# A change to a kernel

A Trainium2 kernel in Tile for eight cores. Each change is traced through the code before it is run; then its result is given, and at the end why.

## The inputs

From the reference program:

~~~python
kernel_name = 'mk_sandwich_d1_jaxref_r8_4f4f7a'
_drawn_inputs = setup_float32
def setup_float32(seed: int=0):
    np.random.seed(seed)
    _w = jnp.asarray
    def _L0_attn_setup():
        import jax, jax.numpy as jnp
        import numpy as np
        B, S, D = (4, 128, 128)
        H, M = (16, 64)
        HD = D // H
        key = jax.random.key(0)
        ks = jax.random.split(key, 8)
        return {'query': jax.random.normal(ks[0], (B, S, D), dtype=jnp.float32), 'w_qkv': jax.random.normal(ks[1], (3 * D, D), dtype=jnp.float32) * D ** (-0.5), 'b_qkv': jax.random.normal(ks[2], (3 * D,), dtype=jnp.float32) * 0.02, 'w_out': jax.random.normal(ks[3], (D, D), dtype=jnp.float32) * D ** (-0.5), 'b_out': jax.random.normal(ks[4], (D,), dtype=jnp.float32) * 0.02, 'freq_q': jax.random.normal(ks[5], (H, M, HD), dtype=jnp.float32), 'freq_k': jax.random.normal(ks[6], (H, M, HD), dtype=jnp.float32), 'freq_v': jax.random.normal(ks[7], (H, M, HD), dtype=jnp.float32)}
    _L0_attn_in = _L0_attn_setup()
    def _L0_ffn_setup():
        import jax, jax.numpy as jnp
        import numpy as np
        B, S, H, F, E, K = (2, 128, 128, 256, 8, 2)
        key = jax.random.key(0)
        ks = jax.random.split(key, 5)
        scale_h = 1.0 / np.sqrt(H)
        scale_f = 1.0 / np.sqrt(F)
        return {'inputs': jax.random.normal(ks[0], (B, S, H), dtype=jnp.float32), 'router_w': jax.random.normal(ks[1], (H, E), dtype=jnp.float32) * scale_h, 'w1': jax.random.normal(ks[2], (E, H, F), dtype=jnp.float32) * scale_h, 'w3': jax.random.normal(ks[3], (E, H, F), dtype=jnp.float32) * scale_h, 'w2': jax.random.normal(ks[4], (E, F, H), dtype=jnp.float32) * scale_f}
    _L0_ffn_in = _L0_ffn_setup()
    _d = {'L0_attn_query': _L0_attn_in['query'], 'L0_attn_w_qkv': _L0_attn_in['w_qkv'], 'L0_attn_b_qkv': _L0_attn_in['b_qkv'], 'L0_attn_w_out': _L0_attn_in['w_out'], 'L0_attn_b_out': _L0_attn_in['b_out'], 'L0_attn_freq_q': _L0_attn_in['freq_q'], 'L0_attn_freq_k': _L0_attn_in['freq_k'], 'L0_attn_freq_v': _L0_attn_in['freq_v'], 'L0_ffn_router_w': _L0_ffn_in['router_w'], 'L0_ffn_w1': _L0_ffn_in['w1'], 'L0_ffn_w3': _L0_ffn_in['w3'], 'L0_ffn_w2': _L0_ffn_in['w2']}
    _x0 = _d['L0_attn_query']
    _d['L0_attn_query'] = jax.random.normal(jax.random.fold_in(jax.random.key(0), 1), (8, 512, 128), dtype=_x0.dtype)
    del _x0
    return _d
def setup_float32(seed=0):
    import zlib
    import numpy as np
    out = dict(_drawn_inputs(seed))
    spreads = {}
    factors = {'L0_attn_b_out': 3.857}
    for name, (base, spread) in spreads.items():
        noise = np.random.default_rng([zlib.crc32(name.encode()), seed]).standard_normal(out[name].shape)
        drawn = base * np.exp(spread * noise) if base else spread * noise
        out[name] = jnp.asarray(drawn.astype(out[name].dtype))
    for name, factor in factors.items():
        out[name] = (out[name] * factor).astype(out[name].dtype)
    return out
def setup_inputs():
    return {k: jnp.asarray(v).astype(jnp.bfloat16) for k, v in setup_float32(0).items()}
~~~

## The kernel

This version passes the check below. Lines that stand in the diff are not repeated here, as marked.

~~~python
import numpy as np
import ml_dtypes
from concourse import mybir
from concourse.libnrt import (
    PhysicalAddress,
    get_dma_mask_from_physical,
    logical_to_physical_core_id,
)
F32 = mybir.dt.float32
BF16 = mybir.dt.bfloat16
ALU = mybir.AluOpType
ACTF = mybir.ActivationFunctionType
AX = mybir.AxisListType
POOL = mybir.EngineType.Pool
SP = mybir.EngineType.SP
S, D, H, M, HD, E, FF = 512, 128, 16, 64, 8, 8, 256
EPS = 1e-5
def input_shard_spec():
    return {"L0_attn_query": (("core_a", "core_b", "hbm"), None, None)}
def _constants():
    t = np.arange(S)
    f = np.arange(M)
# ... lines 23 to 49 stand in the diff
        tc.psum_pool(name="ps", bufs=1) as ps,
    ):
        _n = [0]
# ... lines 53 to 347 stand in the diff
~~~

## The check

Each version is built for the chip and then run in the instruction-level simulator with its race detector on. The run must end, and the outputs must be finite and agree with the reference within bounds. A version can fail by a data race, a semaphore race, a deadlock, NaN or inf, wrong values, a read of memory that it has not written, or a refusal by the build. The simulator fills memory that was never written with NaN and refuses most reads of bytes that still belong to an earlier tile. Tile gives a tile its slot at its first write; tiles of one tag take their slots in the order in which the code first writes them, while other ready work may be reordered; a deadlock over slots is found when the kernel is built. The race detector takes semaphore waits and drains, with what follows from them, as order. Queue order serves between TensorE's matmuls and transposes, except in the row-tile case below; on another engine it does not order a compute instruction's write after an earlier compute instruction's read, whatever the distance. It also counts as data races, when nothing orders them, two engines on one PSUM bank and 32-partition quadrant, reads included; two matmuls from different row tiles of one tiling mode into one bank and quadrant; and two Pool instructions in which different Q7 cores both read or both write the same 16 partitions, the cores being counted from each operand's start partition. A wait on an engine's compute instruction covers its earlier compute instructions. Most reads of SBUF or PSUM bytes last written under another tensor's name are refused, padding included.

## Change 1, to the kernel above

~~~diff
--- before.py
+++ after.py
@@ -23,27 +23,22 @@
     ang = 2.0 * np.pi * ((t[:, None] * f[None, :]) % S) / S
     dft = np.concatenate([np.cos(ang), np.sin(ang)], axis=1)
     dft_p = dft.reshape(128, 4, 128)
-    inv = np.ascontiguousarray(dft_p.transpose(2, 1, 0))
+    inv = np.ascontiguousarray(dft_p.transpose(2, 1, 0)).reshape(128, 512)
     blk = (np.arange(128)[:, None] // HD == np.arange(128)[None, :] // HD).astype(np.float32)
-    ident = np.eye(128)
-    center = np.eye(128) - 1.0 / 128
-    e0 = np.zeros((128, 256))
-    e0[0, 0] = 512.0
-    e0[0, 128] = 1.0
-    c32 = np.concatenate([inv.reshape(128, 512), blk, e0[:, 128:]], axis=1).astype(np.float32)
-    c16 = np.concatenate([ident, center, e0], axis=1).astype(ml_dtypes.bfloat16)
-    d16 = inv.reshape(128, 512).astype(ml_dtypes.bfloat16)
-    return dft_p.reshape(128, 512).astype(np.float32), c32, c16, d16
+    c16 = np.concatenate([np.eye(128), np.eye(128) - 1.0 / 128], axis=1).astype(ml_dtypes.bfloat16)
+    return (dft_p.reshape(128, 512).astype(np.float32), blk, inv.astype(np.float32),
+            inv.astype(ml_dtypes.bfloat16), c16)
 def kernel(tc, ins, outs):
     nc = tc.nc
     V, A, P, PE, SY = nc.vector, nc.scalar, nc.gpsimd, nc.tensor, nc.sync
     x_d = ins["L0_attn_query"]
     out_d = outs[0]
-    np_dft, np_c32, np_c16, np_d16 = _constants()
+    np_dft, np_blk, np_d32, np_d16, np_c16 = _constants()
     dft_d = nc.inline_tensor(np_dft, name="k_dft")
-    c32_d = nc.inline_tensor(np_c32, name="k_c32")
+    blk_d = nc.inline_tensor(np_blk, name="k_blk")
+    d32_d = nc.inline_tensor(np_d32, name="k_d32")
+    d16_d = nc.inline_tensor(np_d16, name="k_d16")
     c16_d = nc.inline_tensor(np_c16, name="k_c16")
-    d16_d = nc.inline_tensor(np_d16, name="k_d16")
     with (
         tc.sbuf_pool(name="sb", bufs=1) as sb,
         tc.sbuf_pool(name="work", bufs=4) as wk,
@@ -53,295 +48,394 @@
         def T(shape, dt=F32, name=None):
             _n[0] += 1
             return sb.tile(list(shape), dt, name=name or f"t{_n[0]}")
-        def PS(tag, bufs=3):
+        def PS(tag):
             _n[0] += 1
-            return ps.tile([128, 512], F32, name=f"p{_n[0]}", tag=tag, bufs=bufs)
-        x = T([128, 4, 128], BF16, "x")
-        SY.dma_start(out=x[:], in_=x_d[0].rearrange("(p c) d -> p c d", c=4))
-        c16 = T([128, 512], BF16, "c16")
-        A.dma_start(out=c16[:], in_=c16_d[:, :])
-        dft = T([128, 4, 128], F32, "dft")
-        SY.dma_start(out=dft[:], in_=dft_d[:, :].rearrange("p (c f) -> p c f", c=4))
-        wq = T([128, 3, 128], BF16, "wq")
-        A.dma_start(out=wq[:], in_=ins["L0_attn_w_qkv"][:, :].rearrange("(j o) d -> o j d", j=3))
-        fr = T([128, 128], BF16, "fr")
-        P.dma_start(out=fr[0:64].rearrange("m (h d) -> m h d", h=H), in_=ins["L0_attn_freq_q"][:, :, :].rearrange("h m d -> m h d"))
-        P.dma_start(out=fr[64:128].rearrange("m (h d) -> m h d", h=H), in_=ins["L0_attn_freq_k"][:, :, :].rearrange("h m d -> m h d"))
-        frv = T([64, 128], BF16, "frv")
-        P.dma_start(out=frv[:].rearrange("m (h d) -> m h d", h=H), in_=ins["L0_attn_freq_v"][:, :, :].rearrange("h m d -> m h d"))
-        wo = T([128, 128], BF16, "wo")
-        SY.dma_start(out=wo[:], in_=ins["L0_attn_w_out"][:, :])
-        rw = T([128, 8], BF16, "rw")
-        SY.dma_start(out=rw[:], in_=ins["L0_ffn_router_w"][:, :])
-        bo = T([128, 1], BF16, "bo")
-        SY.dma_start(out=bo[:], in_=ins["L0_attn_b_out"][:].rearrange("(p a) -> p a", a=1))
-        bq = T([1, 384], BF16, "bq")
-        SY.dma_start(out=bq[:], in_=ins["L0_attn_b_qkv"][:].rearrange("(a p) -> a p", a=1))
-        c32 = T([128, 768], F32, "c32")
-        A.dma_start(out=c32[:], in_=c32_d[:, :])
-        d16 = T([128, 4, 128], BF16, "d16")
-        A.dma_start(out=d16[:], in_=d16_d[:, :].rearrange("p (c f) -> p c f", c=4))
-        w1 = T([128, E, FF], BF16, "w1")
-        w3 = T([128, E, FF], BF16, "w3")
-        w2 = T([128, E, 2, 128], BF16, "w2")
-        SY.dma_start(out=w1[:], in_=ins["L0_ffn_w1"][:, :, :].rearrange("e h f -> h e f"))
-        SY.dma_start(out=w3[:], in_=ins["L0_ffn_w3"][:, :, :].rearrange("e h f -> h e f"))
-        SY.dma_start(out=w2[:], in_=ins["L0_ffn_w2"][:, :, :].rearrange("e (p g) h -> p e g h", g=2))
-        ident, center = c16[:, 0:128], c16[:, 128:256]
-        e512, e1 = c16[0:1, 256:384], c16[0:1, 384:512]
-        d32 = c32[:, 0:512].rearrange("p (c f) -> p c f", c=4)
-        blk = c32[:, 512:640]
-        e1_32 = c32[0:1, 640:768]
-        epst = T([128, 1], F32, "epst")
-        V.memset(epst[:], EPS)
-        mhalf = T([128, 4], F32, "mhalf")
-        P.memset(mhalf[:], -0.5)
-        prod = T([128, 2, 65], F32, "prod")
-        P.memset(prod[:], 0.0)
-        A.preload_act_table_set("natural_log_exp_and_others")
+            return ps.tile([128, 512], F32, name=f"p{_n[0]}", tag=tag, bufs=2)
         recv = T([128, 8, 4, 128], BF16, "recv")
-        s1 = T([128, 4])
-        V.reduce_sum(s1[:], x[:], axis=AX.X)
-        q1 = T([128, 4])
-        junk = T([128, 4, 128], BF16, "junk")
-        for c in range(4):
-            A.activation(junk[:, c], x[:, c], ACTF.Square, accum_out=q1[:, c:c + 1])
-        mean = T([128, 4], F32, "mean")
-        V.tensor_scalar(mean[:], s1[:], 1.0 / 128, None, ALU.mult)
-        nm2 = T([128, 4])
-        V.scalar_tensor_tensor(nm2[:], s1[:], -1.0 / 16384, s1[:], ALU.mult, ALU.mult)
-        var1 = T([128, 4], F32, "var1")
-        V.scalar_tensor_tensor(var1[:], q1[:], 1.0 / 128, nm2[:], ALU.mult, ALU.add)
-        lnv = T([128, 4])
-        A.activation(lnv[:], var1[:], ACTF.Ln, bias=epst[:])
-        r1 = T([128, 4], F32, "r1")
-        A.activation(r1[:], lnv[:], ACTF.Exp, scale=-0.5)
-        xh = T([128, 4, 128], F32, "xh")
-        for c in range(4):
-            V.tensor_scalar(xh[:, c], x[:, c], mean[:, c:c + 1], r1[:, c:c + 1], ALU.subtract, ALU.mult)
-        xf_ps = PS("u")
-        for c in range(4):
-            PE.matmul(xf_ps[:, 0:128], xh[:, c], dft[:, c], start=(c == 0), stop=(c == 3))
-        xf = T([128, 128], F32, "xf")
-        V.tensor_copy(xf[:], xf_ps[:, 0:128])
-        wt_ps = PS("g")
-        for j in range(3):
-            PE.matmul(wt_ps[:, j * 128:(j + 1) * 128], wq[:, j], ident, start=True, stop=True)
-        wt = T([128, 3, 128], F32, "wt")
-        A.copy(wt[:].rearrange("p j d -> p (j d)"), wt_ps[:, 0:384])
-        f_ps = PS("g")
-        PE.matmul(f_ps[:, 0:128], fr[:], ident, start=True, stop=True)
-        PE.matmul(f_ps[:, 128:192], frv[:], ident[0:64, 0:64], start=True, stop=True)
-        ft = T([128, 192], F32, "ft")
-        A.copy(ft[:], f_ps[:, 0:192])
-        gqk = T([128, 64], F32, "gqk")
-        P.tensor_tensor(gqk[:], ft[:, 0:64], ft[:, 64:128], ALU.mult)
-        rwc_ps = PS("g")
-        PE.matmul(rwc_ps[:, 0:8], center, rw[:], start=True, stop=True)
-        rwc_hi = T([128, 8], BF16, "rwc_hi")
-        V.tensor_copy(rwc_hi[:], rwc_ps[:, 0:8])
-        rwc_lo = T([128, 8], BF16, "rwc_lo")
-        V.tensor_tensor(rwc_lo[:], rwc_ps[:, 0:8], rwc_hi[:], ALU.subtract)
-        wo_ps = PS("g")
-        PE.matmul(wo_ps[:, 0:128], wo[:], center, start=True, stop=True)
-        PE.matmul(wo_ps[:, 128:136], wo[:], rwc_hi[:], start=True, stop=False)
-        PE.matmul(wo_ps[:, 128:136], wo[:], rwc_lo[:], start=False, stop=True)
-        PE.matmul(wo_ps[0:1, 144:272], bo[:], center, start=True, stop=True)
-        PE.matmul(wo_ps[0:1, 272:280], bo[:], rwc_hi[:], start=True, stop=False)
-        PE.matmul(wo_ps[0:1, 272:280], bo[:], rwc_lo[:], start=False, stop=True)
-        woc = T([128, 128], BF16, "woc")
-        A.copy(woc[:], wo_ps[:, 0:128])
-        we = T([128, 8], F32, "we")
-        V.tensor_copy(we[:], wo_ps[:, 128:136])
-        boc = T([1, 128], BF16, "boc")
-        A.copy(boc[:], wo_ps[0:1, 144:272])
-        bext = T([1, 8], F32, "bext")
-        V.tensor_copy(bext[:], wo_ps[0:1, 272:280])
-        xt_ps = PS("g")
-        for c in range(4):
-            PE.matmul(xt_ps[:, c * 128:(c + 1) * 128], x[:, c], ident, start=True, stop=True)
-        xt = T([128, 512], BF16, "xt")
-        A.copy(xt[:], xt_ps[:])
-        xz_ps = PS("g")
-        for c in range(4):
-            PE.matmul(xz_ps[:, c * 8:c * 8 + 8], xt[:, c * 128:(c + 1) * 128], rwc_hi[:], start=True, stop=False)
-            PE.matmul(xz_ps[:, c * 8:c * 8 + 8], xt[:, c * 128:(c + 1) * 128], rwc_lo[:], start=False, stop=True)
-        xz = T([128, 4, 8], F32, "xz")
-        V.tensor_copy(xz[:].rearrange("p c e -> p (c e)"), xz_ps[:, 0:32])
-        w2s = T([128, 16], F32, "w2s")
-        w2c = T([128, E, 2, 128], BF16, "w2c")
-        w2f = w2[:].rearrange("p e g h -> p (e g) h")
-        w2cf = w2c[:].rearrange("p e g h -> p (e g) h")
-        for i in range(4):
-            V.reduce_sum(w2s[:, i * 4:i * 4 + 4], w2f[:, i * 4:i * 4 + 4], axis=AX.X)
-        w2mf = T([128, 16], F32, "w2mf")
-        V.tensor_scalar(w2mf[:], w2s[:], 1.0 / 128, None, ALU.mult)
-        for i in range(4):
-            P.tensor_tensor(w2cf[:, i * 4:i * 4 + 4], w2f[:, i * 4:i * 4 + 4],
-                            w2mf[:, i * 4:i * 4 + 4].unsqueeze(2).to_broadcast([128, 4, 128]), ALU.subtract)
-        qkv_ps = {}
-        for j, tag in ((1, "u"), (0, "u"), (2, "u")):
-            t = PS(tag)
-            PE.matmul(t[:, 0:128], bq[:, j * 128:(j + 1) * 128], e512, start=True, stop=False)
-            PE.matmul(t[:, 0:128], wt[:, j], xf[:], start=False, stop=True)
-            qkv_ps[j] = t
-        kg = T([128, 2, 64], F32, "kg")
-        V.tensor_tensor(kg[:], qkv_ps[1][:, 0:128].rearrange("p (r f) -> p r f", r=2),
-                        gqk[:].unsqueeze(1).to_broadcast([128, 2, 64]), ALU.mult)
-        V.tensor_tensor(prod[:, :, 0:64], qkv_ps[0][:, 0:128].rearrange("p (r f) -> p r f", r=2), kg[:], ALU.mult)
-        vf = T([128, 2, 64], F32, "vf")
-        V.tensor_tensor(vf[:], qkv_ps[2][:, 0:128].rearrange("p (r f) -> p r f", r=2),
-                        ft[:, 128:192].unsqueeze(1).to_broadcast([128, 2, 64]), ALU.mult)
-        sc_ps = PS("y", 2)
-        PE.matmul(sc_ps[:, 0:65], blk, prod[:, 0], start=True, stop=False)
-        PE.matmul(sc_ps[:, 0:65], blk, prod[:, 1], start=False, stop=True)
-        nmx = T([128, 1], F32, "nmx")
-        V.reduce_max(nmx[:], sc_ps[:, 0:65], axis=AX.X, negate=True)
-        ex = T([128, 65], F32, "ex")
-        den0 = T([128, 1], F32, "den0")
-        A.activation(ex[:], sc_ps[:, 0:65], ACTF.Exp, bias=nmx[:], accum_out=den0[:])
-        den = T([128, 1], F32, "den")
-        V.scalar_tensor_tensor(den[:], ex[:, 64:65], float(S - M - 1), den0[:], ALU.mult, ALU.add)
-        rden = T([128, 1], F32, "rden")
-        V.reciprocal(rden[:], den[:])
-        o16 = T([128, 2, 64], BF16, "o16")
-        o32 = T([128, 2, 64], F32, "o32")
-        exb = ex[:, 0:64].unsqueeze(1).to_broadcast([128, 2, 64])
-        V.scalar_tensor_tensor(o16[:], exb, rden[:], vf[:], ALU.mult, ALU.mult)
-        V.scalar_tensor_tensor(o32[:], exb, rden[:], vf[:], ALU.mult, ALU.mult)
-        ow_ps = PS("u")
-        PE.matmul(ow_ps[:, 0:128], e1, boc[:], start=True, stop=False)
-        PE.matmul(ow_ps[:, 0:128], o16[:].rearrange("p r f -> p (r f)"), woc[:], start=False, stop=True)
-        oe_ps = PS("u")
-        PE.matmul(oe_ps[:, 0:8], e1_32, bext[:], start=True, stop=False)
-        PE.matmul(oe_ps[:, 0:8], o32[:].rearrange("p r f -> p (r f)"), we[:], start=False, stop=True)
-        ow = T([128, 128], BF16, "ow")
-        V.tensor_copy(ow[:], ow_ps[:, 0:128])
-        oe = T([128, 8], F32, "oe")
-        V.tensor_copy(oe[:], oe_ps[:, 0:8])
-        a_ps = [PS("g"), PS("g")]
-        for c in range(4):
-            PE.matmul(a_ps[c // 2][:, (c % 2) * 128:(c % 2) * 128 + 128], d16[:, c], ow[:], start=True, stop=True)
-        az_ps = PS("y", 2)
-        for c in range(4):
-            PE.matmul(az_ps[:, c * 8:c * 8 + 8], d32[:, c], oe[:], start=True, stop=True)
-        def a_c(c):
-            return a_ps[c // 2][:, (c % 2) * 128:(c % 2) * 128 + 128]
-        qa = T([128, 4], F32, "qa")
-        sxa = T([128, 4], F32, "sxa")
-        for c in range(4):
-            A.activation(junk[:, c], a_c(c), ACTF.Square, accum_out=qa[:, c:c + 1])
-        junk2 = T([128, 4, 128], BF16, "junk2")
-        for c in range(4):
-            V.scalar_tensor_tensor(junk2[:, c], a_c(c), 1.0, x[:, c], ALU.mult, ALU.mult, accum_out=sxa[:, c:c + 1])
-        lna = T([128, 4])
-        A.activation(lna[:], qa[:], ACTF.Ln, bias=epst[:], scale=1.0 / 128)
-        ra = T([128, 4], F32, "ra")
-        A.activation(ra[:], lna[:], ACTF.Exp, scale=-0.5)
-        u_ = T([128, 4])
-        V.tensor_tensor(u_[:], qa[:], ra[:], ALU.mult)
-        w_ = T([128, 4])
-        V.scalar_tensor_tensor(w_[:], sxa[:], 2.0, u_[:], ALU.mult, ALU.add)
-        w2_ = T([128, 4])
-        V.tensor_tensor(w2_[:], w_[:], ra[:], ALU.mult)
-        v2 = T([128, 4])
-        V.scalar_tensor_tensor(v2[:], w2_[:], 1.0 / 128, var1[:], ALU.mult, ALU.add)
-        ln2 = T([128, 4])
-        A.activation(ln2[:], v2[:], ACTF.Ln, bias=epst[:])
-        r2 = T([128, 4], F32, "r2")
-        A.activation(r2[:], ln2[:], ACTF.Exp, scale=-0.5)
-        A.preload_act_table(ACTF.Silu)
-        x1 = T([128, 4, 128], F32, "x1")
-        for c in range(4):
-            V.scalar_tensor_tensor(x1[:, c], a_c(c), ra[:, c:c + 1], x[:, c], ALU.mult, ALU.add)
-        xh2 = T([128, 4, 128], BF16, "xh2")
-        for c in range(4):
-            V.tensor_scalar(xh2[:, c], x1[:, c], mean[:, c:c + 1], r2[:, c:c + 1], ALU.subtract, ALU.mult)
-        xT_ps = PS("g")
-        for c in range(4):
-            PE.matmul(xT_ps[:, c * 128:(c + 1) * 128], xh2[:, c], ident, start=True, stop=True)
-        xT = T([128, 512], BF16, "xT")
-        A.copy(xT[:], xT_ps[:])
-        z = T([128, 4, 8], F32, "z")
-        V.tensor_tensor(z[:], az_ps[:, 0:32].rearrange("p (c e) -> p c e", c=4),
-                        ra[:].unsqueeze(2).to_broadcast([128, 4, 8]), ALU.mult)
-        z2 = T([128, 4, 8], F32, "z2")
-        V.tensor_tensor(z2[:], z[:], xz[:], ALU.add)
-        mx = T([128, 4, 8], F32, "mx")
-        for c in range(4):
-            V.max(mx[:, c], z2[:, c])
-        dz = T([128, 4])
-        V.tensor_tensor(dz[:], mx[:, :, 0], mx[:, :, 1], ALU.subtract)
-        dl = T([128, 4])
-        V.tensor_tensor(dl[:], dz[:], r2[:], ALU.mult)
-        th = T([128, 4])
-        A.activation(th[:], dl[:], ACTF.Tanh, scale=0.5)
-        pa = T([128, 4])
-        pb = T([128, 4])
-        V.tensor_scalar(pa[:], th[:], 0.5, 0.5, ALU.mult, ALU.add)
-        V.tensor_scalar(pb[:], th[:], -0.5, 0.5, ALU.mult, ALU.add)
-        ma = T([128, 4, 8])
-        mb = T([128, 4, 8])
-        V.tensor_tensor(ma[:], z2[:], mx[:, :, 0:1].to_broadcast([128, 4, 8]), ALU.is_equal)
-        V.tensor_tensor(mb[:], z2[:], mx[:, :, 1:2].to_broadcast([128, 4, 8]), ALU.is_equal)
-        ca = T([128, 4, 8])
-        cb = T([128, 4, 8])
-        V.tensor_tensor(ca[:], ma[:], pa[:].unsqueeze(2).to_broadcast([128, 4, 8]), ALU.mult)
-        V.tensor_tensor(cb[:], mb[:], pb[:].unsqueeze(2).to_broadcast([128, 4, 8]), ALU.mult)
-        comb = T([128, 4, 8], BF16, "comb")
-        V.tensor_tensor(comb[:], ca[:], cb[:], ALU.add)
-        xs = T([128, E, 512], BF16, "xs")
-        with tc.collective(replica_groups=[list(range(8))], shared_outs=[recv[:]], sems=2) as cc:
-            for hf in range(2):
-                ts = slice(hf * 256, hf * 256 + 256)
-                y_ps = [PS("y", 2), PS("y", 2)]
-                for e in range(E):
-                    g_ps = PS("g")
-                    for f2 in range(2):
-                        PE.matmul(g_ps[:, f2 * 256:f2 * 256 + 256], w1[:, e, f2::2], xT[:, ts], start=True, stop=True)
-                    sg = wk.tile([128, 512], BF16, name=f"sg{hf}{e}", tag="sg", bufs=8)
-                    A.activation(sg[:], g_ps[:], ACTF.Silu)
-                    cb_ps = PS("u")
-                    for c in range(2):
-                        PE.matmul(cb_ps[:, c * 128:c * 128 + 128],
-                                  comb[:, 2 * hf + c, e:e + 1].to_broadcast([128, 128]), ident, start=True, stop=True)
-                    if hf == 0:
-                        V.tensor_tensor(xs[:, e, ts], cb_ps[:, 0:256], xT[:, ts], ALU.mult)
-                    else:
-                        cbs = wk.tile([128, 256], BF16, name=f"cbs{hf}{e}", tag="cbs", bufs=4)
-                        A.copy(cbs[:], cb_ps[:, 0:256])
-                        P.tensor_tensor(xs[:, e, ts], cbs[:], xT[:, ts], ALU.mult)
-                    u_ps = PS("u")
-                    for f2 in range(2):
-                        PE.matmul(u_ps[:, f2 * 256:f2 * 256 + 256], w3[:, e, f2::2], xs[:, e, ts], start=True, stop=True)
-                    hh = wk.tile([128, 512], BF16, name=f"hh{hf}{e}", tag="hh", bufs=4)
-                    V.tensor_tensor(hh[:], u_ps[:], sg[:], ALU.mult)
-                    for c in range(2):
-                        for f2 in range(2):
-                            PE.matmul(y_ps[c][:, 0:128], hh[:, f2 * 256 + c * 128:f2 * 256 + c * 128 + 128],
-                                      w2c[:, e, f2], start=(e == 0 and f2 == 0), stop=(e == E - 1 and f2 == 1))
-                qy = T([128, 2], F32, f"qy{hf}")
-                for c in range(2):
-                    A.activation(junk[:, c], y_ps[c][:, 0:128], ACTF.Square, accum_out=qy[:, c:c + 1])
-                vy = T([128, 2], F32, f"vy{hf}")
-                V.tensor_scalar(vy[:], qy[:], 1.0 / 128, EPS, ALU.mult, ALU.add)
-                ry = T([128, 2], F32, f"ry{hf}")
-                P.tensor_tensor(ry[:], vy[:], mhalf[:, 0:2], ALU.pow)
-                for c in range(2):
-                    V.scalar_tensor_tensor(recv[:, 0, 2 * hf + c], y_ps[c][:, 0:128], ry[:, c:c + 1],
-                                           x1[:, 2 * hf + c], ALU.mult, ALU.add)
-                half = slice(2 * hf, 2 * hf + 2)
-                for arm in tc.SwitchCoreId([POOL, SP]):
-                    r = arm.logical % 8
-                    base = arm.logical - r
-                    phys = lambda lg: logical_to_physical_core_id(lg, arm.node_id_4, trn_type="TRN2")
-                    if r:
-                        dst = PhysicalAddress.from_phys(phys(base))
-                        cc.remote_dma(recv[:, r, half], recv[:, 0, half], remote_sem=cc.sems[hf],
-                                      pid=dst.pnc, routing_id=dst.rid,
-                                      dma_engine_mask=get_dma_mask_from_physical(phys(arm.logical), phys(base)))
-                    else:
-                        cc.wait_entry_barrier(synchronizes=[recv[:, 1:8, half]])
-                        total = sum(bin(get_dma_mask_from_physical(phys(base + k), phys(base))).count("1") for k in range(1, 8))
-                        cc.wait_inc(cc.sems[hf], total, acquire=[recv[:, 1:8, half]])
-                        SY.dma_start(out=out_d[:, :, :].rearrange("b (p c) d -> p b c d", c=4)[:, :, half], in_=recv[:, :, half])
+        with (
+            tc.manual_schedule(),
+            tc.collective(replica_groups=[list(range(8))], shared_outs=[recv[:]], sems=2) as cc,
+        ):
+            _body(tc, nc, ins, x_d, out_d, dft_d, blk_d, d32_d, d16_d, c16_d, T, PS, wk, recv, cc)
+def _body(tc, nc, ins, x_d, out_d, dft_d, blk_d, d32_d, d16_d, c16_d, T, PS, wk, recv, cc):
+    V, A, P, PE, SY = nc.vector, nc.scalar, nc.gpsimd, nc.tensor, nc.sync
+    x = T([128, 4, 128], BF16, "x")
+    SY.dma_start(out=x[:], in_=x_d[0].rearrange("(p c) d -> p c d", c=4))
+    c16 = T([128, 256], BF16, "c16")
+    SY.dma_start(out=c16[:], in_=c16_d[:, :])
+    wq = T([128, 3, 128], BF16, "wq")
+    SY.dma_start(out=wq[:], in_=ins["L0_attn_w_qkv"][:, :].rearrange("(j o) d -> o j d", j=3))
+    dft = T([128, 4, 128], F32, "dft")
+    SY.dma_start(out=dft[:], in_=dft_d[:, :].rearrange("p (c f) -> p c f", c=4))
+    fr = T([128, 128], BF16, "fr")
+    P.dma_start(out=fr[0:64].rearrange("m (h d) -> m h d", h=H), in_=ins["L0_attn_freq_q"][:, :, :].rearrange("h m d -> m h d"))
+    P.dma_start(out=fr[64:128].rearrange("m (h d) -> m h d", h=H), in_=ins["L0_attn_freq_k"][:, :, :].rearrange("h m d -> m h d"))
+    frv = T([64, 128], BF16, "frv")
+    P.dma_start(out=frv[:].rearrange("m (h d) -> m h d", h=H), in_=ins["L0_attn_freq_v"][:, :, :].rearrange("h m d -> m h d"))
+    wo = T([128, 128], BF16, "wo")
+    SY.dma_start(out=wo[:], in_=ins["L0_attn_w_out"][:, :])
+    rw = T([128, 8], BF16, "rw")
+    SY.dma_start(out=rw[:], in_=ins["L0_ffn_router_w"][:, :])
+    bo = T([128, 1], BF16, "bo")
+    SY.dma_start(out=bo[:], in_=ins["L0_attn_b_out"][:].rearrange("(p a) -> p a", a=1))
+    bq = T([1, 384], BF16, "bq")
+    SY.dma_start(out=bq[:], in_=ins["L0_attn_b_qkv"][:].rearrange("(a p) -> a p", a=1))
+    blk = T([128, 128], F32, "blk")
+    SY.dma_start(out=blk[:], in_=blk_d[:, :])
+    w1 = T([128, E, FF], BF16, "w1")
+    w3 = T([128, E, FF], BF16, "w3")
+    w2 = T([128, E, 2, 128], BF16, "w2")
+    SY.dma_start(out=w2[:], in_=ins["L0_ffn_w2"][:, :, :].rearrange("e (p g) h -> p e g h", g=2))
+    d16 = T([128, 4, 128], BF16, "d16")
+    SY.dma_start(out=d16[:], in_=d16_d[:, :].rearrange("p (c f) -> p c f", c=4))
+    d32 = T([128, 4, 128], F32, "d32")
+    SY.dma_start(out=d32[:], in_=d32_d[:, :].rearrange("p (c f) -> p c f", c=4))
+    SY.dma_start(out=w1[:], in_=ins["L0_ffn_w1"][:, :, :].rearrange("e h f -> h e f"))
+    SY.dma_start(out=w3[:], in_=ins["L0_ffn_w3"][:, :, :].rearrange("e h f -> h e f"))
+    ident, center = c16[:, 0:128], c16[:, 128:256]
+    A.preload_act_table_set("natural_log_exp_and_others")
+    wz = T([128, 512], BF16, "wz")
+    V.memset(wz[:], 0.0)
+    epst = T([128, 1], F32, "epst")
+    V.memset(epst[:], EPS)
+    mhalf = T([128, 4], F32, "mhalf")
+    V.memset(mhalf[:], -0.5)
+    prod = T([128, 2, 65], F32, "prod")
+    V.memset(prod[:], 0.0)
+    e512 = T([1, 128], BF16, "e512")
+    V.memset(e512[:], 0.0)
+    V.memset(e512[:, 0:1], 512.0)
+    e1 = T([1, 128], BF16, "e1")
+    V.memset(e1[:], 0.0)
+    V.memset(e1[:, 0:1], 1.0)
+    e1_32 = T([1, 128], F32, "e1_32")
+    V.memset(e1_32[:], 0.0)
+    V.memset(e1_32[:, 0:1], 1.0)
+    def warm(n, cols=512):
+        t = PS("c")
+        for _ in range(n):
+            PE.matmul(t[:, 0:cols], wz[:, 0:128], wz[:, 0:cols], start=True, stop=True)
+    warm(5)
+    s1 = T([128, 4])
+    V.reduce_sum(s1[:], x[:], axis=AX.X)
+    q1 = T([128, 4])
+    junk = T([128, 4, 128], BF16, "junk")
+    for c in range(3):
+        A.activation(junk[:, c], x[:, c], ACTF.Square, accum_out=q1[:, c:c + 1])
+    V.scalar_tensor_tensor(junk[:, 3], x[:, 3], 1.0, x[:, 3], ALU.mult, ALU.mult, accum_out=q1[:, 3:4])
+    nm2 = T([128, 4])
+    V.scalar_tensor_tensor(nm2[:], s1[:], -1.0 / 16384, s1[:], ALU.mult, ALU.mult)
+    var1 = T([128, 4], F32, "var1")
+    V.scalar_tensor_tensor(var1[:], q1[:], 1.0 / 128, nm2[:], ALU.mult, ALU.add)
+    lnv = T([128, 4])
+    A.activation(lnv[:], var1[:], ACTF.Ln, bias=epst[:])
+    r1 = T([128, 4], F32, "r1")
+    A.activation(r1[:], lnv[:], ACTF.Exp, scale=-0.5)
+    xt_ps = PS("y")
+    for c in range(4):
+        PE.matmul(xt_ps[:, c * 128:(c + 1) * 128], x[:, c], ident, start=True, stop=True)
+    wt_ps = PS("g")
+    for j in range(3):
+        PE.matmul(wt_ps[:, j * 128:(j + 1) * 128], wq[:, j], ident, start=True, stop=True)
+    wtb = T([128, 384], BF16, "wtb")
+    V.tensor_copy(wtb[:], wt_ps[:, 0:384])
+    mean = T([128, 4], F32, "mean")
+    V.tensor_scalar(mean[:], s1[:], 1.0 / 128, None, ALU.mult)
+    xc = T([128, 4, 128], F32, "xc")
+    P.tensor_tensor(xc[:], x[:], mean[:].unsqueeze(2).to_broadcast([128, 4, 128]), ALU.subtract)
+    hident = T([128, 128], BF16, "hident")
+    P.tensor_scalar(hident[:], ident, 0.5, None, ALU.mult)
+    warm(2)
+    wj_ps = PS("g")
+    PE.matmul(wj_ps[:, 0:384], center, wtb[:], start=True, stop=True)
+    xh = T([128, 4, 128], F32, "xh")
+    for c in (0, 1):
+        V.tensor_scalar(xh[:, c], x[:, c], r1[:, c:c + 1], None, ALU.mult)
+    for c in (2, 3):
+        A.activation(xh[:, c], x[:, c], ACTF.Identity, scale=r1[:, c:c + 1])
+    xf_ps = PS("u")
+    for i, c in enumerate((0, 2, 1, 3)):
+        PE.matmul(xf_ps[:, 0:128], xh[:, c], dft[:, c], start=(i == 0), stop=(i == 3))
+    wt = T([128, 384], F32, "wt")
+    A.copy(wt[:], wj_ps[:, 0:384])
+    xt = T([128, 512], BF16, "xt")
+    A.copy(xt[:], xt_ps[:])
+    xf = T([128, 128], F32, "xf")
+    V.tensor_copy(xf[:], xf_ps[:, 0:128])
+    f_ps = PS("g")
+    PE.matmul(f_ps[:, 0:128], fr[:], ident, start=True, stop=True)
+    PE.matmul(f_ps[:, 128:192], frv[:], ident[0:64, 0:64], start=True, stop=True)
+    ft = T([128, 192], F32, "ft")
+    V.tensor_copy(ft[:], f_ps[:, 0:192])
+    gqk = T([128, 64], F32, "gqk")
+    V.tensor_tensor(gqk[:], ft[:, 0:64], ft[:, 64:128], ALU.mult)
+    rwc_ps = PS("y")
+    PE.matmul(rwc_ps[:, 0:8], center, rw[:], start=True, stop=True)
+    rwc_hi = T([128, 8], BF16, "rwc_hi")
+    V.tensor_copy(rwc_hi[:], rwc_ps[:, 0:8])
+    rwc_lo = T([128, 8], BF16, "rwc_lo")
+    V.tensor_tensor(rwc_lo[:], rwc_ps[:, 0:8], rwc_hi[:], ALU.subtract)
+    w2s = T([128, 16], F32, "w2s")
+    w2mf = T([128, 16], F32, "w2mf")
+    w2c = T([128, E, 2, 128], BF16, "w2c")
+    w2f = w2[:].rearrange("p e g h -> p (e g) h")
+    w2cf = w2c[:].rearrange("p e g h -> p (e g) h")
+    def w2sum(a, b):
+        V.reduce_sum(w2s[:, a:b], w2f[:, a:b], axis=AX.X)
+    def w2sub(a, b):
+        V.tensor_scalar(w2mf[:, a:b], w2s[:, a:b], 1.0 / 128, None, ALU.mult)
+        P.tensor_tensor(w2cf[:, a:b], w2f[:, a:b], w2mf[:, a:b].unsqueeze(2).to_broadcast([128, b - a, 128]), ALU.subtract)
+    qkv_ps = {}
+    for j, tag in ((1, "u"), (0, "u"), (2, "g")):
+        t = PS(tag)
+        PE.matmul(t[:, 0:128], bq[:, j * 128:(j + 1) * 128], e512[:], start=True, stop=False)
+        PE.matmul(t[:, 0:128], wt[:, j * 128:(j + 1) * 128], xf[:], start=False, stop=True)
+        qkv_ps[j] = t
+    kg = T([128, 2, 64], F32, "kg")
+    V.tensor_tensor(kg[:], qkv_ps[1][:, 0:128].rearrange("p (r f) -> p r f", r=2),
+                    gqk[:].unsqueeze(1).to_broadcast([128, 2, 64]), ALU.mult)
+    V.tensor_tensor(prod[:, :, 0:64], qkv_ps[0][:, 0:128].rearrange("p (r f) -> p r f", r=2), kg[:], ALU.mult)
+    vf = T([128, 2, 64], F32, "vf")
+    V.tensor_tensor(vf[:], qkv_ps[2][:, 0:128].rearrange("p (r f) -> p r f", r=2),
+                    ft[:, 128:192].unsqueeze(1).to_broadcast([128, 2, 64]), ALU.mult)
+    sc_ps = PS("u")
+    PE.matmul(sc_ps[:, 0:65], blk[:], prod[:, 0], start=True, stop=False)
+    PE.matmul(sc_ps[:, 0:65], blk[:], prod[:, 1], start=False, stop=True)
+    wo_ps = PS("c")
+    PE.matmul(wo_ps[:, 0:128], wo[:], center, start=True, stop=True)
+    PE.matmul(wo_ps[:, 128:136], wo[:], rwc_hi[:], start=True, stop=False)
+    PE.matmul(wo_ps[:, 128:136], wo[:], rwc_lo[:], start=False, stop=True)
+    PE.matmul(wo_ps[0:1, 144:272], bo[:], center, start=True, stop=True)
+    PE.matmul(wo_ps[0:1, 272:280], bo[:], rwc_hi[:], start=True, stop=False)
+    PE.matmul(wo_ps[0:1, 272:280], bo[:], rwc_lo[:], start=False, stop=True)
+    xz_ps = PS("y")
+    for c in range(4):
+        PE.matmul(xz_ps[:, c * 8:c * 8 + 8], xt[:, c * 128:(c + 1) * 128], rwc_hi[:], start=True, stop=False)
+        PE.matmul(xz_ps[:, c * 8:c * 8 + 8], xt[:, c * 128:(c + 1) * 128], rwc_lo[:], start=False, stop=True)
+    nmx = T([128, 1], F32, "nmx")
+    V.reduce_max(nmx[:], sc_ps[:, 0:65], axis=AX.X, negate=True)
+    ex = T([128, 65], F32, "ex")
+    den0 = T([128, 1], F32, "den0")
+    woc = T([128, 128], BF16, "woc")
+    boc = T([1, 128], BF16, "boc")
+    A.copy(woc[:], wo_ps[:, 0:128])
+    A.copy(boc[:], wo_ps[0:1, 144:272])
+    A.activation(ex[:], sc_ps[:, 0:65], ACTF.Exp, bias=nmx[:], accum_out=den0[:])
+    we = T([128, 8], F32, "we")
+    V.tensor_copy(we[:], wo_ps[:, 128:136])
+    bext = T([1, 8], F32, "bext")
+    V.tensor_copy(bext[:], wo_ps[0:1, 272:280])
+    den = T([128, 1], F32, "den")
+    V.scalar_tensor_tensor(den[:], ex[:, 64:65], float(S - M - 1), den0[:], ALU.mult, ALU.add)
+    rden = T([128, 1], F32, "rden")
+    V.reciprocal(rden[:], den[:])
+    o16 = T([128, 2, 64], BF16, "o16")
+    o32 = T([128, 2, 64], F32, "o32")
+    exb = ex[:, 0:64].unsqueeze(1).to_broadcast([128, 2, 64])
+    V.scalar_tensor_tensor(o16[:], exb, rden[:], vf[:], ALU.mult, ALU.mult)
+    V.scalar_tensor_tensor(o32[:], exb, rden[:], vf[:], ALU.mult, ALU.mult)
+    ow_ps = PS("u")
+    PE.matmul(ow_ps[:, 0:128], e1[:], boc[:], start=True, stop=False)
+    PE.matmul(ow_ps[:, 0:128], o16[:].rearrange("p r f -> p (r f)"), woc[:], start=False, stop=True)
+    oe_ps = PS("u")
+    PE.matmul(oe_ps[:, 0:8], e1_32[:], bext[:], start=True, stop=False)
+    PE.matmul(oe_ps[:, 0:8], o32[:].rearrange("p r f -> p (r f)"), we[:], start=False, stop=True)
+    ow = T([128, 128], BF16, "ow")
+    V.tensor_copy(ow[:], ow_ps[:, 0:128])
+    oe = T([128, 8], F32, "oe")
+    V.tensor_copy(oe[:], oe_ps[:, 0:8])
+    xz = T([128, 4, 8], F32, "xz")
+    V.tensor_copy(xz[:].rearrange("p c e -> p (c e)"), xz_ps[:, 0:32])
+    a_ps = [PS("y"), PS("y")]
+    for c in range(4):
+        PE.matmul(a_ps[c // 2][:, (c % 2) * 128:(c % 2) * 128 + 128], d16[:, c], ow[:], start=True, stop=True)
+    az_ps = PS("u")
+    for c in range(4):
+        PE.matmul(az_ps[:, c * 8:c * 8 + 8], d32[:, c], oe[:], start=True, stop=True)
+    def a_c(c):
+        return a_ps[c // 2][:, (c % 2) * 128:(c % 2) * 128 + 128]
+    vp1 = T([128, 4], F32, "vp1")
+    V.tensor_scalar(vp1[:], var1[:], 1.0, None, ALU.add)
+    qa = T([128, 4], F32, "qa")
+    sxa = T([128, 4], F32, "sxa")
+    for c in range(4):
+        A.activation(junk[:, c], a_c(c), ACTF.Square, accum_out=qa[:, c:c + 1])
+    junk2 = T([128, 4, 128], BF16, "junk2")
+    for c in range(4):
+        V.scalar_tensor_tensor(junk2[:, c], a_c(c), 1.0 / 64, x[:, c], ALU.mult, ALU.mult, accum_out=sxa[:, c:c + 1])
+    lna = T([128, 4])
+    A.activation(lna[:], qa[:], ACTF.Ln, bias=epst[:], scale=1.0 / 128)
+    ra = T([128, 4], F32, "ra")
+    A.activation(ra[:], lna[:], ACTF.Exp, scale=-0.5)
+    t1 = T([128, 4])
+    V.scalar_tensor_tensor(t1[:], ra[:], -EPS, sxa[:], ALU.mult, ALU.add)
+    t2 = T([128, 4])
+    V.tensor_tensor(t2[:], t1[:], ra[:], ALU.mult)
+    v2 = T([128, 4])
+    V.tensor_tensor(v2[:], t2[:], vp1[:], ALU.add)
+    ln2 = T([128, 4])
+    A.activation(ln2[:], v2[:], ACTF.Ln, bias=epst[:])
+    r2 = T([128, 4], F32, "r2")
+    A.activation(r2[:], ln2[:], ACTF.Exp, scale=-0.5)
+    A.preload_act_table(ACTF.Silu)
+    warm(6)
+    x1c = T([128, 4, 128], BF16, "x1c")
+    dg = T([128, 4, 128], BF16, "dg")
+    xT = T([128, 512], BF16, "xT")
+    def residual(c):
+        V.scalar_tensor_tensor(x1c[:, c], a_c(c), ra[:, c:c + 1], xc[:, c], ALU.mult, ALU.add)
+    def diag(c):
+        V.tensor_scalar(dg[:, c], ident, r2[:, c:c + 1], None, ALU.mult)
+    def transpose(cs, tag):
+        t = PS(tag)
+        for i, c in enumerate(cs):
+            PE.matmul(t[:, i * 128:(i + 1) * 128], x1c[:, c], dg[:, c], start=True, stop=True)
+        return t
+    residual(0)
+    residual(1)
+    diag(0)
+    diag(1)
+    xtA = transpose((0, 1), "g")
+    z = T([128, 4, 8], F32, "z")
+    V.tensor_tensor(z[:], az_ps[:, 0:32].rearrange("p (c e) -> p c e", c=4),
+                    ra[:].unsqueeze(2).to_broadcast([128, 4, 8]), ALU.mult)
+    V.tensor_copy(xT[:, 0:256], xtA[:, 0:256])
+    z2 = T([128, 4, 8], F32, "z2")
+    V.tensor_tensor(z2[:], z[:], xz[:], ALU.add)
+    mx = T([128, 4, 8], F32, "mx")
+    for c in range(4):
+        V.max(mx[:, c], z2[:, c])
+    sm = T([128, 4])
+    V.tensor_tensor(sm[:], mx[:, :, 0], mx[:, :, 1], ALU.add)
+    dd = T([128, 4, 8])
+    V.scalar_tensor_tensor(dd[:], z2[:], 2.0, sm[:].unsqueeze(2).to_broadcast([128, 4, 8]), ALU.mult, ALU.subtract)
+    dr = T([128, 4, 8])
+    V.tensor_tensor(dr[:], dd[:], r2[:].unsqueeze(2).to_broadcast([128, 4, 8]), ALU.mult)
+    sel = T([128, 4, 8])
+    V.tensor_tensor(sel[:], z2[:], mx[:, :, 1:2].to_broadcast([128, 4, 8]), ALU.is_ge)
+    th = T([128, 4, 8])
+    comb = T([128, 4, 8], BF16, "comb")
+    xs = T([128, E, 512], BF16, "xs")
+    sgs, hhs, cbps = {}, {}, {}
+    y_ps = {}
+    def G(i):
+        hf, e = divmod(i, E)
+        g_ps = PS("g")
+        for f2 in range(2):
+            PE.matmul(g_ps[:, f2 * 256:f2 * 256 + 256], w1[:, e, f2::2], xT[:, hf * 256:hf * 256 + 256], start=True, stop=True)
+        sgs[i] = wk.tile([128, 512], BF16, name=f"sg{i}", tag="sg", bufs=12)
+        A.activation(sgs[i][:], g_ps[:], ACTF.Silu)
+    def CB(p):
+        hf, q = divmod(p, 4)
+        t = PS("c")
+        for k in range(2):
+            for c in range(2):
+                PE.matmul(t[:, k * 256 + c * 128:k * 256 + c * 128 + 128],
+                          comb[:, 2 * hf + c, 2 * q + k:2 * q + k + 1].to_broadcast([128, 128]), hident[:], start=True, stop=True)
+        cbps[p] = t
+    def XS(p, direct=False):
+        hf, q = divmod(p, 4)
+        src = cbps.pop(p)[:]
+        if not direct:
+            cbs = wk.tile([128, 512], BF16, name=f"cbs{p}", tag="cbs", bufs=3)
+            A.copy(cbs[:], src)
+            src = cbs[:]
+        o = xs[:, 2 * q:2 * q + 2, hf * 256:hf * 256 + 256]
+        (V if direct else P).tensor_tensor(o, src.rearrange("p (e t) -> p e t", e=2),
+                                           xT[:, hf * 256:hf * 256 + 256].unsqueeze(1).to_broadcast([128, 2, 256]), ALU.mult)
+    def U(i):
+        hf, e = divmod(i, E)
+        u_ps = PS("u")
+        for f2 in range(2):
+            PE.matmul(u_ps[:, f2 * 256:f2 * 256 + 256], w3[:, e, f2::2], xs[:, e, hf * 256:hf * 256 + 256], start=True, stop=True)
+        hhs[i] = wk.tile([128, 512], BF16, name=f"hh{i}", tag="hh", bufs=4)
+        V.tensor_tensor(hhs[i][:], u_ps[:], sgs.pop(i)[:], ALU.mult)
+    def W(i):
+        hf, e = divmod(i, E)
+        if e == 0:
+            y_ps[hf] = [PS("y"), PS("y")]
+        hh = hhs.pop(i)
+        for c in range(2):
+            for f2 in range(2):
+                PE.matmul(y_ps[hf][c][:, 0:128], hh[:, f2 * 256 + c * 128:f2 * 256 + c * 128 + 128],
+                          w2c[:, e, f2], start=(e == 0 and f2 == 0), stop=(e == E - 1 and f2 == 1))
+    x1 = T([128, 4, 128], F32, "x1")
+    def addmean(c):
+        P.tensor_scalar(x1[:, c], x1c[:, c], mean[:, c:c + 1], None, ALU.add)
+    qy = [T([128, 2], F32, f"qy{h}") for h in range(2)]
+    ry = [T([128, 2], F32, f"ry{h}") for h in range(2)]
+    def squares(hf):
+        for c in range(2):
+            A.activation(junk[:, c], y_ps[hf][c][:, 0:128], ACTF.Square, accum_out=qy[hf][:, c:c + 1])
+    def rstd_pow(hf):
+        vy = T([128, 2], F32, f"vy{hf}")
+        V.tensor_scalar(vy[:], qy[hf][:], 1.0 / 128, EPS, ALU.mult, ALU.add)
+        P.tensor_tensor(ry[hf][:], vy[:], mhalf[:, 0:2], ALU.pow)
+    def rstd_act(hf):
+        ly = T([128, 2], F32, f"ly{hf}")
+        A.activation(ly[:], qy[hf][:], ACTF.Ln, bias=epst[:], scale=1.0 / 128)
+        A.activation(ry[hf][:], ly[:], ACTF.Exp, scale=-0.5)
+    def output(hf, c):
+        V.scalar_tensor_tensor(recv[:, 0, 2 * hf + c], y_ps[hf][c][:, 0:128], ry[hf][:, c:c + 1],
+                               x1[:, 2 * hf + c], ALU.mult, ALU.add)
+    def gather(hf):
+        half = slice(2 * hf, 2 * hf + 2)
+        for arm in tc.SwitchCoreId([POOL, SP]):
+            r = arm.logical % 8
+            base = arm.logical - r
+            phys = lambda lg: logical_to_physical_core_id(lg, arm.node_id_4, trn_type="TRN2")
+            if r:
+                dst = PhysicalAddress.from_phys(phys(base))
+                cc.remote_dma(recv[:, r, half], recv[:, 0, half], remote_sem=cc.sems[hf],
+                              pid=dst.pnc, routing_id=dst.rid,
+                              dma_engine_mask=get_dma_mask_from_physical(phys(arm.logical), phys(base)))
+            else:
+                cc.wait_entry_barrier(synchronizes=[recv[:, 1:8, half]])
+                total = sum(bin(get_dma_mask_from_physical(phys(base + k), phys(base))).count("1") for k in range(1, 8))
+                cc.wait_inc(cc.sems[hf], total, acquire=[recv[:, 1:8, half]])
+                SY.dma_start(out=out_d[:, :, :].rearrange("b (p c) d -> p b c d", c=4)[:, :, half], in_=recv[:, :, half])
+    G(0)
+    A.activation(th[:], dr[:], ACTF.Tanh, scale=0.5)
+    V.scalar_tensor_tensor(comb[:], th[:], 1.0, sel[:], ALU.add, ALU.mult)
+    for a in range(0, 16, 4):
+        w2sum(a, a + 4)
+        w2sub(a, a + 4)
+    G(1)
+    G(2)
+    CB(0)
+    XS(0, direct=True)
+    CB(1)
+    XS(1)
+    for i in range(16):
+        if i + 3 < 16:
+            G(i + 3)
+        if i % 2 == 0 and i // 2 + 2 < 8:
+            CB(i // 2 + 2)
+            XS(i // 2 + 2)
+        U(i)
+        if i == 0:
+            residual(2)
+            residual(3)
+            diag(2)
+            diag(3)
+            xtB = transpose((2, 3), "g")
+            A.copy(xT[:, 256:512], xtB[:, 0:256])
+        if i:
+            W(i - 1)
+        if i in (2, 3, 4, 5):
+            addmean(i - 2)
+        if i == 9:
+            squares(0)
+            rstd_pow(0)
+        if i == 11:
+            output(0, 0)
+            output(0, 1)
+        if i == 13:
+            gather(0)
+            A.preload_act_table_set("natural_log_exp_and_others")
+    W(15)
+    squares(1)
+    rstd_act(1)
+    output(1, 0)
+    output(1, 1)
+    gather(1)
~~~

### Trace

1. Hunks in order.
- Constants: `e0`, the joined `c32` and the wide `c16` go. `blk`, `d32`, `d16` and a 256-column `c16` become separate inline tensors.
- `PS`: the `bufs` argument goes, and each tag has `bufs=2`. Tags used are `c`, `g`, `u`, `y`, of one [128, 512] F32 tile each.
- The body moves into `_body`, inside `tc.manual_schedule()` and the collective.
- Loads: `SY` takes most of them; `e512`, `e1`, `e1_32`, `wz`, `mhalf` are built by `V.memset`.
- Front: centred weights `wj_ps`, `xc`, `hident`, `warm`.
- Attention and statistics: the second variance is rewritten with `vp1`, `t1`, `t2`.
- Router: one `tanh` over [128, 4, 8] gives `comb`.
- FFN: a 16-trip pipeline of `G`, `CB`, `XS`, `U`, `W`, then `squares`, `output`, `gather`.

2. PSUM space. A tile is 512 × 4 = 2048 bytes, one bank. Four tags times two slots make 8 banks, and the PSUM page of the Trainium skill gives 8 banks per partition. It fits exactly, with no spare slot for any tag.

3. Do the new small operands have writers? `e512[:, 0:1]` is set to 512.0 over a zeroed row, and `e1`, `e1_32` likewise. `prod` column 64 is zero from its memset. `wz` is zeroed before `warm(5)`. `x1c`, `dg` and `xT` are written half by half: chunks 0 and 1 before the loop, chunks 2 and 3 at `i == 0`. The first reader of `xT[:, 256:512]` is `G(8)` at i = 5, and `XS(4)`, at i = 4, reads the columns too; both follow the trip-0 `A.copy(xT[:, 256:512], xtB[:, 0:256])`. These reads are covered.

4. Is the mathematics the same? LayerNorm without the mean subtraction uses `wj_ps = center.T @ wtb`, so centring is moved into the weights. The variance: var(x) + 2·sxa_raw·ra/128 + ra²·qa/128. With ra² = 1/(qa/128 + EPS) the last term is 1 − EPS·ra². `sxa` carries 1/64, and `t1·ra + vp1` gives just that sum. The router: `dd` = 2z − m1 − m2, so the top entry gives +(m1 − m2) and the second its negative. (tanh + 1) times `hident` of 0.5 gives the two softmax weights. The values agree.

5. Engine rules. `P` reads `xc`, `x1c`, `cbs`, `ident`, `w2f`: all SBUF. `XS(direct=True)` reads PSUM on `V`. Every PSUM reader is `V` or `A`. Each VectorE instruction here has one PSUM tensor input. Nothing is illegal there.

6. Tags `u`, `g`, `c` in written order.
- `u`: xf, qkv1, qkv0, sc, ow, oe, az, then `U(0)`... Each third tile follows the reads of the first in the code: `az_ps` needs `ow_ps`, whose copy into `ow` stands above it.
- `g`: wt, wj, f, qkv2, xtA, `G(0)`, `G(1)`, `G(2)`, `G(3)`, xtB, `G(4)`. Each tile's read by `A` or `V` is written immediately or long before the reuse.
- `c`: warm, warm, wo, warm, CB(0), CB(1), CB(2). `CB(2)` at i = 0 needs the slot of CB(0) or CB(1), read by `XS(0, direct=True)` and `XS(1)` before the loop.

No cycle shows in these three.

7. Tag `y`, early part. xt_ps takes slot 0, rwc_ps slot 1, and xz_ps slot 0 after `A.copy(xt[:], xt_ps[:])`. `a_ps[0]` takes slot 1, and `a_ps[1]` slot 0 after the `xz` copy written just above it. `y_ps[0]` is made in `W(0)`, at i = 1. The last readers of `a_ps` are `residual(2)` and `residual(3)`, at i = 0. That reuse is in order.

8. Tag `y`, the turn from half 0 to half 1. Who frees the two banks before `y_ps[1]` is written? `W(8)` has e = 0, so `y_ps[hf] = [PS("y"), PS("y")]` runs for hf = 1. `W(i - 1)` with i = 9 calls it. Trip 9 in written order: `G(12)`; no CB; `U(9)`; `W(8)`; then `squares(0)` and `rstd_pow(0)`. Trip 10: `G(13)`, `CB(7)`, `XS(7)`, `U(10)`, `W(9)`. Trip 11: `G(14)`, `U(11)`, `W(10)`, then `output(0, 0)`, `output(0, 1)`.
The `y_ps[0]` tiles are both live: `squares(0)` reads them after `W(8)` in the code, and `output(0, c)` reads `y_ps[0][c][:, 0:128]` two trips later. Two slots exist, both held, and `W(8)` wants a new tile.

9. Does another order rescue it? If the scheduler could move ready work, `squares(0)`, `rstd_pow(0)` and both outputs depend only on `W(7)` and earlier results, so they could run before `W(8)`. But the body stands inside `tc.manual_schedule()`, whose name and the hand-made interleaving of warm-up and pipeline calls indicate written order per engine. Its implementation is not printed. Under that order:
- TensorE stops at the first matmul of `W(8)`, waiting for the release of `y_ps[0][0]`, which follows `output(0, 0)`.
- VectorE, after `U(9)`'s `hh` and the small `vy`, comes to `U(10)`'s `V.tensor_tensor(hhs[i][:], u_ps[:], ...)`. It needs `U(10)`'s matmuls, which stand behind `W(8)` on TensorE.
- `output(0, 0)` stands behind the `hh` of `U(10)` and of `U(11)` on VectorE.

So TensorE waits for VectorE, and VectorE waits for TensorE: a cycle. Moving only ScalarE ahead does not open it, since the final reader is on VectorE.

10. Could the new tile be given slots without the release? Both older tiles still have a reader to come, and each fills a bank, so sharing would put `W(8)`'s start matmul over data `output(0, c)` needs. A release depends on all accessors of the tile, so the allocator has to hold them.

11. Remaining places, briefly. `sg` has 12 buffers against at most about four live, `hh` 4 against two, `cbs` 3 with its `P` reader written directly behind. `gather(0)` at i = 13 reads `recv[:, 0, 0:2]`, after `output(0, *)`; `gather(1)` uses the other half and semaphore `cc.sems[1]`. The two halves have separate waits, so no semaphore mix appears.

12. Weighing. One fault was found, and it depends on no data: at trip 9 `W(8)` asks for two `y` slots while half 0's tiles wait for `output(0, *)` at trip 11, behind work that needs TensorE past `W(8)`. A slot deadlock is found when the kernel is built, before any value or race can be seen. The remaining doubt is whether `manual_schedule` keeps the written order. The forecast is a deadlock over tag `y`.

Verdict before the run: it deadlocks (chance of passing: 8 in 100).

### Result

The version deadlocked.

~~~text
concourse.bass_interp.DeadlockException: Deadlock detected!
Tile p146_613 (needed by I-615, InstMatmult from kernel.py::360) is waiting for a slot of tag 'y' of pool 'ps' (bufs=2); all of that tag's slots are held by p124_463, p125_464.
If the tiles on a line above must be live at the same time, raise bufs= for their tag or give some of them another tag.
Core 0, ins I-616, InstMatmult from kernel.py::360 deadlocked waiting for instruction I-615, InstMatmult from kernel.py::360 to start in instruction I-616
Core 0, ins I-617, InstMatmult from kernel.py::360 deadlocked waiting for instruction I-616, InstMatmult from kernel.py::360 to start in instruction I-617
Core 0, ins I-625, InstMatmult from kernel.py::325 deadlocked waiting for instruction I-618, InstMatmult from kernel.py::360 to start in instruction I-625
Core 0, ins I-626, InstMatmult from kernel.py::325 deadlocked waiting for instruction I-625, InstMatmult from kernel.py::325 to start in instruction I-626
Core 0, ins I-628, InstActivation from kernel.py::327 deadlocked waiting for instruction I-626, InstMatmult from kernel.py::325 to complete in instruction I-628
Core 0, ins I-628, InstActivation from kernel.py::327 deadlocked waiting for instruction I-625, InstMatmult from kernel.py::325 to complete in instruction I-628
Core 0, ins I-630, InstMatmult from kernel.py::333 deadlocked waiting for instruction I-626, InstMatmult from concourse/kernel
~~~

## Trying a fix

Step 8 found this fault: p146_613 is `y_ps[1][0]`, wanted by I-615 in `W(8)`, and the holders p124_463 and p125_464 are the `y_ps[0]` pair. The repair places `squares(0)`, `rstd_pow(0)` and both `output(0, c)` calls after `W(7)` and before `W(8)`: trip 8.

~~~diff
--- before.py
+++ after.py
@@ -425,8 +425,7 @@
         if i in (2, 3, 4, 5):
             addmean(i - 2)
-        if i == 9:
+        if i == 8:
             squares(0)
             rstd_pow(0)
-        if i == 11:
             output(0, 0)
             output(0, 1)
~~~

`W(7)` ends half 0 in trip 8, so all readers of its two `y` banks now precede `W(8)`, and none needs TensorE work behind it. `addmean(0)` and `addmean(1)` stand in trips 2 and 3, so `x1` is ready. No tile or slot is added. The deadlock could have hidden a race in `gather(0)` or a value fault at the end, but the gather lines and the printed arithmetic hold up, so a pass is likely. Chance of passing: 83 in 100.

The patched version passed the check.

The pass confirms that with half 0's readers in trip 8 both `y` slots are free for `W(8)`, and that the check finds no second fault behind the deadlock; the patched version was not run on a chip. The patch cures the fault. It gives up the gap that let `output(0, c)` trail into trip 11. Trip 9, with the same calls before its `W(8)`, would be another place, untested.

## Why change 1 failed

The deciding rule: a tile keeps its slot until its last accessor, here a reader, has finished, and tag `y` has `bufs=2`, one bank per tile. The kernel before the change also took two `y` tiles per half, but wrote the squares and the output of half 0 before the `PS("y")` calls of half 1, so no reader of the old pair stood behind a matmul of the new one.

On a chip. The build stops while the instructions are being ordered, so no program exists and nothing reaches a chip.

The trace in hindsight. The forecast was right. Steps 8 and 9 decided it and hold. Step 3 is false in part: it calls `G(8)` at i = 5 the first reader of `xT[:, 256:512]`, but `XS(4)` at i = 4 reads those columns earlier; both still follow the copy at i = 0. Step 5 is false in part: it lists `xc` among what `P` reads, but `P` writes `xc`, from `x` and `mean`, and `V` reads it; all of these are in SBUF. It also gives each VectorE instruction one PSUM tensor input, where many have none; what holds, and what the rule asks, is at most one. Step 1 is false in part: `d16` and `c16` were separate inline tensors already, and only `blk` and `d32` become so. None of this alters the cycle. Step 9 took the meaning of `tc.manual_schedule()` from its name, and its code is not printed; the message agrees with written order, since an unrestricted scheduler could have run `output(0, c)` before `W(8)`. The patched version, which changes only where these calls are written, passed, and that agrees as well.

To carry over. When a hand-ordered pipeline delays the last read of an accumulator past the first write of the next one, count the tag's live tiles at that write against `bufs`, and look for the delayed reader behind work that needs the stalled engine.
